# A change to a kernel

A Trainium2 kernel in raw Bass. Each change is traced through the code before it is run; then its result is given, and at the end why.

## The inputs

The reference program's inputs, by name, type and shape:

~~~text
L0_attn_x: float32 [2, 4096, 256]
L0_attn_Wq: float32 [256, 256]
L0_attn_Wk: float32 [256, 256]
L0_attn_Wv: float32 [256, 256]
L0_attn_Walpha: float32 [256, 16]
L0_attn_Wbeta: float32 [256, 16]
L0_attn_A_log: float32 [16]
L0_attn_dt_bias: float32 [16]
L0_attn_Wgate: float32 [256, 256]
L0_attn_Wout: float32 [256, 256]
L0_attn_rms_w: float32 [16]
L0_ffn_gate_w: float32 [32, 256]
L0_ffn_gate_b: float32 [32]
L0_ffn_w1: float32 [32, 257, 1024]
L0_ffn_w2: float32 [32, 1025, 256]
L0_c: float32 [2, 256]
L0_wmod: float32 [256, 1536]
L1_attn_q_w: float32 [256, 256]
L1_attn_q_b: float32 [256]
L1_attn_k_w: float32 [256, 256]
L1_attn_k_b: float32 [256]
L1_attn_v_w: float32 [256, 256]
L1_attn_v_b: float32 [256]
L1_attn_pk_w: float32 [256, 256]
L1_attn_pk_b: float32 [256]
L1_attn_pv_w: float32 [256, 256]
L1_attn_pv_b: float32 [256]
L1_ffn_gate_w: float32 [12, 256]
L1_ffn_expert_bias: float32 [12]
L1_ffn_w1: float32 [8, 512, 256]
L1_ffn_w2: float32 [8, 256, 512]
L1_c: float32 [2, 256]
L1_wmod: float32 [256, 1536]
~~~

## The kernel

This version passes the check below. Parts that the changes do not touch are left out, as marked.

~~~python
import concourse.bass as bass
from concourse import mybir
from concourse.alu_op_type import AluOpType as ALU
from contextlib import ExitStack
F32 = mybir.dt.float32
ACT = mybir.ActivationFunctionType
AX = mybir.AxisListType
AP = bass.AP
BATCH, SEQ, DIM = 2, 4096, 256
TOKENS = BATCH * SEQ
P = 128
HALVES = DIM // P
HEADS, HEAD = 16, 16
CHUNK = 16
# ... lines 15 to 17 left out
MODS = 6 * DIM
MOD_SA, MOD_CA, MOD_GA, MOD_SB, MOD_CB, MOD_GB = range(6)
START = 1
def at(signals):
    return signals + START
# ... lines 23 to 42 left out
    def __init__(self, engine, sem, start=0):
        self.engine, self.sem, self.start, self.steps = engine, sem, start, 0
# ... lines 45 to 62 left out
def build_modulation(nc, d):
    with ExitStack() as ctx:
        sb = lambda name, shape: ctx.enter_context(nc.sbuf_tensor(name, shape, F32))
        sem = Semaphores(nc, ctx, "")
# ... lines 67 to 71 left out
        out_ps = ctx.enter_context(nc.psum_tensor("mod_ps", [BATCH, 2, 4 * 512], F32))
# ... lines 73 to 75 left out
        with nc.Block() as block:
# ... lines 77 to 93 left out
            def _(act):
# ... lines 95 to 97 left out
                for l in range(2):
                    ins = act.copy(rows[:, l, :], out_ps[:, l, 0:MODS])
                    ins.then_inc(copied, 1)
# ... lines 101 to 110 left out
            def _(vec):
# ... lines 112 to 117 left out
                for m in (MOD_GA, MOD_GB):
# ... lines 119 to 125 left out
                    ins = vec.tensor_tensor(part[:, :, m, :], tmp[:, 0], tmp[:, 1], ALU.mult)
# ... lines 127 to 146 left out
def layernorm_scale(vec, seq, x, moments, scale_shift, tiles, rooted, rooted_value, out=None):
# ... lines 148 to 154 left out
def layernorm_steps(vec, seq, x, stats, moments, scale_shift, tiles, rooted, rooted_value, variances_ready, variances_value, out=None):
# ... lines 156 to 160 left out
TILES_OF_GROUP = CHUNK
PAIRS = CHUNK * CHUNK * HEADS
UNITS, WIDTH = 4, 64
# ... lines 164 to 168 left out
def build_delta_chunks(nc, d, gamma_last):
# ... lines 170 to 172 left out
    with ExitStack() as ctx:
        sb = lambda name, shape: ctx.enter_context(nc.sbuf_tensor(name, shape, F32))
        ps = lambda name, shape: ctx.enter_context(nc.psum_tensor(name, shape, F32))
        sem = Semaphores(nc, ctx, "dc_")
        weights = sb("dc_weights", [P, HALVES, PROJ])
        ident = sb("dc_ident", [P, P])
# ... lines 179 to 208 left out
        h_ready, turned, hT_ready, projected, copied, gate_ready, gate_out = map(sem, (
# ... lines 210 to 221 left out
        TURNS = 2 * T
        QK_STORES = 1 + UNITS
        PAIRED = TILES_OF_GROUP // 2
        tile_rows = lambda dram, tile: dram.rearrange("(i p) f -> i p f", p=P)[bass.ds(tile, 1)].rearrange("a p f -> (a p) f")
        sem.start()
        with nc.Block() as block:
            @block.sync
            def _(sync):
                sync.dma_start(weights[:, :, :], d["w_proj"].rearrange("(k p) n -> p k n", p=P)).then_inc(consts, 16)
                sync.dma_start(ident[:, :], d["ident"]).then_inc(consts, 16)
# ... lines 232 to 234 left out
                def load_tiles(before):
                    sync.wait_ge(out_done, at((before + 1) * 48))
                    for n in range(TILES_OF_GROUP):
                        i, tile, pair = n % 2, before * TILES_OF_GROUP + n, before * PAIRED + n // 2
                        sync.wait_ge(tile_solved[i], at(pair))
                        sync.dma_start(inverse[i][:, :, :].rearrange("p h t -> p (h t)"), tile_rows(d["inverse"], tile)).then_inc(tile_in[i], 16)
                        sync.dma_start(sides[i][:, :, :].rearrange("p a f -> p (a f)"), tile_rows(d["vk"], tile)).then_inc(tile_in[i], 16)
                def load_rows(g):
                    sync.wait_ge(turned, at(g * TURNS))
# ... lines 244 to 246 left out
                def group(g, before, more):
# ... lines 248 to 256 left out
                    for u in range(UNITS):
                        sync.dma_start(unit_rows(d["k"], u, g * P, P), qk[:, :, DIM + unit_column(u):DIM + unit_column(u) + WIDTH]).then_inc(qk_stored, 16)
# ... lines 259 to 275 left out
            def _(pe):
                pe.wait_ge(consts, at(80))
                def turn(g, n):
                    if n == 0:
                        pe.wait_ge(h_ready, at(g + 1))
                    if n >= 2:
                        pe.wait_ge(hT_ready, at(g * TURNS + n - 1))
                    else:
                        pe.wait_ge(hT_ready, at(g * TURNS))
                        pe.wait_ge(last_copied, at(g))
                    for k in range(HALVES):
                        mm = pe.transpose(tr_ps[n % 2][:, k * P:(k + 1) * P], h[:, n % T, k * P:(k + 1) * P], ident[:, :])
                    mm.then_inc(turned, 1)
                def project(g, n, solved):
                    pe.wait_ge(hT_ready, at(g * TURNS + n + 1))
                    i, j = n % 2, n % T
                    if n < T:
                        parts = (qk_ps, 0, 512), (ab_ps, 1024, PROJ)
                        pe.wait_ge(copied, at((g * T + j - 1) * 2 if j >= 2 else g * T * 2))
                        if j < 2 and solved is not None:
                            pe.wait_ge(tile_copied[i], at(solved * PAIRED))
# ... lines 297 to 304 left out
                def solve_tiles(before, projections):
                    pe.wait_ge(copied, at(projections * T * 2))
                    for n in range(TILES_OF_GROUP):
                        i, pair = n % 2, before * PAIRED + n // 2
                        pe.wait_ge(tile_copied[i], at(pair))
                        pe.wait_ge(tile_in[i], at((pair + 1) * 32))
                        pe.wait_ge(blocks_ready[i], at(pair + 1))
# ... lines 312 to 315 left out
                def group(g, before):
                    turn(g, 0)
                    for n in range(TURNS):
                        if n + 1 < TURNS:
                            turn(g, n + 1)
# ... lines 321 to 324 left out
                    pe.wait_ge(hT_ready, at((g + 1) * TURNS))
                    for k in range(HALVES):
                        mm = pe.transpose(tr_ps[0][:, k * P:(k + 1) * P], last[:, k * 8:(k + 1) * 8, :].rearrange("p h j -> p (h j)"), ident[:, :])
# ... lines 328 to 333 left out
            def _(act):
                act.wait_ge(consts, at(80))
                act.activation(rate[:, 1, :], rate[:, 0, :], ACT.Exp).then_inc(rate_ready, 1)
                def solve_tiles(before):
                    for n in range(TILES_OF_GROUP + 1):
                        if n < TILES_OF_GROUP:
                            i, pair = n % 2, before * PAIRED + n // 2
                            act.wait_ge(tile_solved[i], at(pair))
                            act.wait_ge(tile_in[i], at((pair + 1) * 32))
                            for c in range(TILE_CHUNKS):
                                ins = act.activation(blocks[i][:, :, c, :], inverse[i][:, :, :], ACT.Copy, scale=chunk_mask[:, c:c + 1])
                            ins.then_inc(blocks_ready[i], 1)
                        if n > 0:
                            m = n - 1
                            i, pair = m % 2, before * PAIRED + m // 2
                            act.wait_ge(tile_out[i], at(pair * 16))
                            act.wait_ge(tile_solved[i], at(pair + 1))
                            act.copy(vw[i][:, :, :].rearrange("p a f -> p (a f)"), qk_ps[i][:, :]).then_inc(tile_copied[i], 1)
                            act.wait_ge(tile_copied[i], at(pair + 1))
                            act.dma_start(tile_rows(d["vw"], before * TILES_OF_GROUP + m), vw[i][:, :, :].rearrange("p a f -> p (a f)")).then_inc(tile_out[i], 16)
                def project(g, half):
                    for j in range(T + 1):
                        n = half * T + j
                        if j < T:
                            act.wait_ge(turned, at(g * TURNS + n + 1))
                            act.wait_ge(projected, at(g * TURNS + n - 1 if n >= 2 else g * TURNS))
                            act.copy(hT[n % 2][:, :, :].rearrange("p k t -> p (k t)"), tr_ps[n % 2][:, 0:2 * P]).then_inc(hT_ready, 1)
                        if j > 0:
                            i = j - 1
                            act.wait_ge(projected, at(g * TURNS + n))
                            if half == 0:
                                act.copy(qk[:, i, :], qk_ps[i % 2][:, :]).then_inc(copied, 1)
                                act.copy(ab[:, i, :], ab_ps[i % 2][:, 0:AB]).then_inc(copied, 1)
                            else:
                                if i == 0:
                                    act.wait_ge(out_done, at(g * 48))
                                act.copy(vk[:, i, 0:DIM], vg_ps[i % 2][:, 0:DIM]).then_inc(v_copied, 1)
                                act.wait_ge(gate_out[i % 2], at((g * (T // 2) + i // 2) * 16))
                                act.copy(gate[i % 2][:, :], vg_ps[i % 2][:, DIM:2 * DIM]).then_inc(gate_ready, 1)
# ... lines 373 to 375 left out
                def group(g, before, more):
# ... lines 377 to 383 left out
                    act.activation(small[:, EZ, :], small[:, AZ, :], ACT.Exp, scale=-1.0).then_inc(z_exp, 1)
                    project(g, 1)
                    act.wait_ge(dt_ready, at(g + 1))
                    act.activation(small[:, ALPHA, :], small[:, DT, :], ACT.Exp, scale=-1.0).then_inc(z_exp, 1)
# ... lines 388 to 391 left out
                    act.copy(gamma_last[:, :, bass.ds(g * P, P)], tr_ps[0][:, 0:2 * P].rearrange("p (k c) -> p k c", k=HALVES)).then_inc(last_copied, 1)
                    if more:
                        root(g + 1)
                root(0)
                group(0, None, more=True)
                with act.Fori(1, GROUPS - 1) as g:
                    group(g, g - 1, more=True)
                group(GROUPS - 1, GROUPS - 2, more=False)
# ... lines 400 to 404 left out
            def _(vec):
# ... lines 406 to 412 left out
                def normalize(seq, g):
# ... lines 414 to 417 left out
                    seq.done(vec.tensor_tensor(h[:, :, :], h[:, :, :], mod[:, 1:2, :].broadcast_to([P, T, DIM]), ALU.mult))
                    seq.wait()
                    seq.tell(vec.tensor_tensor(h[:, :, :], h[:, :, :], mod[:, 0:1, :].broadcast_to([P, T, DIM]), ALU.add), h_ready, g + 1)
                def group(g, more):
# ... lines 422 to 425 left out
                    for a in range(2):
# ... lines 427 to 430 left out
                        ins = vec.tensor_reduce(norms[:, 0, a, :], scratch[:, :].rearrange("p (n e) -> p n e", e=HEAD), AX.X, ALU.add)
                        if a == 0:
                            seq.done(ins)
                        else:
                            seq.tell(ins, norms_ready, g + 1)
# ... lines 436 to 438 left out
                    seq.tell(vec.tensor_tensor(sm(Z), ab[:, :, 0:HEADS], dt_bias[:, :].unsqueeze(1).broadcast_to([P, T, HEADS]), ALU.add), z_ready, g + 1)
# ... lines 440 to 469 left out
                    seq.tell(vec.tensor_tensor(sm(DT), sm(DT), rate[:, 1:2, :].broadcast_to([P, T, HEADS]), ALU.mult), dt_ready, g + 1)
# ... lines 471 to 488 left out
                    seq.done(vec.tensor_tensor(sm(GAMMA), view(decay[:, :], [1, T], [T, HEADS]),
                                               sm(ALPHA)[:, 0:1, :].broadcast_to([P, T, HEADS]), ALU.mult))
# ... lines 491 to 504 left out
                    if more:
# ... lines 506 to 517 left out
                    for r in range(1, T - 1):
# ... lines 519 to 525 left out
                        ins = vec.tensor_tensor(rest, rest, product, ALU.add)
                        if r == T - 2:
                            seq.tell(ins, solved_ready, g + 1)
                        else:
                            seq.done(ins)
                    seq.wait()
                    vec.wait_ge(v_copied, at((g + 1) * T))
                    seq.tell(vec.tensor_tensor(heads_of(vk, 0), heads_of(vk, 0), spread(sm(BETA), HEAD), ALU.mult), vk_out_ready, g + 1)
                    return seq.steps
                first = Chain(vec, order)
                normalize(first, 0)
                assert first.steps == NORM_STEPS, first.steps
                assert group(0, more=True) == VEC_STEPS
                with vec.Fori(1, GROUPS - 1) as g:
                    group(g, more=True)
                group(GROUPS - 1, more=False)
BATCH_TILES = SEQ // P
def build_state_scan(nc, d, gamma_last):
    N = TILE_CHUNKS
    with ExitStack() as ctx:
        sb = lambda name, shape: ctx.enter_context(nc.sbuf_tensor("ss_" + name, shape, F32))
        ps = lambda name, shape: ctx.enter_context(nc.psum_tensor("ss_" + name, shape, F32))
        sem = Semaphores(nc, ctx, "ss_")
        both = range(2)
        ident = sb("ident", [P, P])
        block_mask = sb("block_mask", [P, WIDTH])
        wq_rows = [sb(f"wq_rows{i}", [P, BATCH, 2, DIM]) for i in both]
        k_rows = [sb(f"k_rows{i}", [P, BATCH, N, WIDTH]) for i in both]
        u_rows = [sb(f"u_rows{i}", [P, BATCH, N, WIDTH]) for i in both]
        solved = [sb(f"solved{i}", [P, BATCH, N, WIDTH]) for i in both]
# ... lines 556 to 563 stand in the diff
        consts, cleared = map(sem, ("consts", "cleared"))
        rows_in = [sem(f"rows_in{i}") for i in both]
        out_done = [sem(f"out_done{i}") for i in both]
        turned, wq_ready, gammas_ready = map(sem, ("turned", "wq_ready", "gammas_ready"))
        state_read = [sem(f"state_read{b}") for b in range(BATCH)]
# ... lines 569 to 575 stand in the diff
        vw_c = d["vw"].rearrange("(b i c t) f -> b i t c f", b=BATCH, c=N, t=CHUNK)
# ... lines 577 to 583 stand in the diff
            return slice(u // HALVES * WIDTH, (u // HALVES + 1) * WIDTH)
        def tile_chunks(dram, u, b, tile):
            return dram[u, :, bass.ds(tile * N + b * (CHUNKS // BATCH), N), :]
        sem.start()
        with nc.Block() as block:
            @block.sync
            def _(sync):
                sync.dma_start(ident[:, :], d["ident"]).then_inc(consts, 16)
                sync.dma_start(block_mask[:, :], d["block_mask"]).then_inc(consts, 16)
                sync.wait_ge(cleared, at(4))
                def load(tile, i):
                    for b in range(BATCH):
                        sync.dma_start(wq_rows[i][:, b, 0, :], vw_v[b, bass.ds(tile, 1), :, DIM:2 * DIM].rearrange("a p f -> (a p) f")).then_inc(rows_in[i], 16)
                        sync.dma_start(wq_rows[i][:, b, 1, :], q_v[b, bass.ds(tile, 1), :, :].rearrange("a p f -> (a p) f")).then_inc(rows_in[i], 16)
                        for u in range(UNITS):
                            sync.dma_start(k_rows[i][rows_of(u), b, :, :], tile_chunks(d["k"], u, b, tile)).then_inc(rows_in[i], 16)
                            sync.dma_start(u_rows[i][rows_of(u), b, :, :],
                                           vw_c[b, bass.ds(tile, 1), :, :, unit_column(u):unit_column(u) + WIDTH].rearrange("a t c f -> (a t) c f")).then_inc(rows_in[i], 16)
                def store(tile, i):
                    for b in range(BATCH):
                        for u in range(UNITS):
                            sync.dma_start(tile_chunks(d["u"], u, b, tile), solved[i][u * QUAD:u * QUAD + CHUNK, b, :, :]).then_inc(out_done[i], 16)
                            sync.dma_start(tile_chunks(d["qs"], u, b, tile), solved[i][u * QUAD + CHUNK:(u + 1) * QUAD, b, :, :]).then_inc(out_done[i], 16)
                def tile_pair(ii, more):
                    for i in both:
                        tile = ii * 2 + i
                        for b in range(BATCH):
                            sync.wait_ge(state_written[b], at((tile + 1) * N))
                        if more:
                            load(tile + 2, i)
                        store(tile, i)
                for i in both:
                    load(i, i)
                with sync.Fori(0, PAIR - 1) as ii:
                    tile_pair(ii, more=True)
                tile_pair(PAIR - 1, more=False)
                for i in both:
                    sync.wait_ge(out_done[i], at(PAIR * STORES))
# ... lines 622 to 639 stand in the diff
                                for u in range(UNITS):
# ... lines 641 to 667 stand in the diff
                        act.wait_ge(gammas_ready, at((tile + 1) * BATCH))
                        for c in range(N):
# ... lines 670 to 681 stand in the diff
            @block.vector
            def _(vec):
                for i in both:
                    vec.memset(u_rows[i][:, :, :, :], 0.0).then_inc(cleared, 1)
                    vec.memset(wq[i][:, :, :, :, :], 0.0).then_inc(cleared, 1)
                for b in range(BATCH):
                    vec.memset(state[b][:, :, :], 0.0).then_inc(state_ready[b], 1)
                vec.wait_ge(consts, at(32))
                def take_gammas(tile, i, used):
# ... lines 691 to 696 stand in the diff
                        vec.wait_ge(rows_in[i], at((ii + 1) * LOADS))
                        vec.wait_ge(out_done[i], at(ii * STORES))
                        for c in range(N):
# ... lines 700 to 715 stand in the diff
BATCH_TILES = SEQ // P
def flat(tile):
    return tile.rearrange("p t f -> p (t f)")
def build_delta_outputs(nc, d):
    T = CHUNK
    LATE = T // 2
    VEC_STEPS = 13
    FIRST_LOADS = 16 * (1 + 2 * UNITS)
    with ExitStack() as ctx:
        sb = lambda name, shape: ctx.enter_context(nc.sbuf_tensor("do_" + name, shape, F32))
        ps = lambda name, shape: ctx.enter_context(nc.psum_tensor("do_" + name, shape, F32))
        sem = Semaphores(nc, ctx, "do_")
        ident = sb("ident", [P, P])
        w_out = sb("w_out", [P, HALVES, DIM])
        rms_w = sb("rms_w", [P, HEAD])
        both = range(2)
        u = [sb(f"u{i}", [P, T, DIM]) for i in both]
        o = [sb(f"o{i}", [P, T, DIM]) for i in both]
        qkd = [sb(f"qkd{i}", [P, PAIRS]) for i in both]
        gate = [sb(f"gate{i}", [P, T, DIM]) for i in both]
        x = [sb(f"x{i}", [P, T, DIM]) for i in both]
        ga = [sb(f"ga{i}", [P, DIM]) for i in both]
        scratch = [sb(f"scratch{i}", [P, T * DIM]) for i in both]
        rms = sb("rms", [P, 2, T * HEADS])
        oT = [sb(f"oT{i}", [P, HALVES, P]) for i in range(2)]
        gated = [sb(f"gated{i}", [P, DIM]) for i in range(2)]
        tr_ps = [ps(f"tr_ps{i}", [P, 512]) for i in range(2)]
        late_ps = ps("late_ps", [P, LATE * DIM])
        y_ps = [ps(f"y_ps{i}", [P, 512]) for i in range(2)]
        consts, order, gate_silu, gate_scaled, rms_ready, rms_rooted, o_ready = map(sem, (
            "consts", "order", "gate_silu", "gate_scaled", "rms_ready", "rms_rooted", "o_ready"))
        turned, oT_ready, projected, y_used, x_ready = map(sem, ("turned", "oT_ready", "projected", "y_used", "x_ready"))
        first_in, rows_in, x_out = ([sem(f"{n}{i}") for i in both] for n in ("first_in", "rows_in", "x_out"))
        product_ready, summed = sem("product_ready"), sem("summed")
        sem.start()
        with nc.Block() as block:
            @block.sync
            def _(sync):
                sync.dma_start(ident[:, :], d["ident"]).then_inc(consts, 16)
                sync.dma_start(w_out[:, :, :], d["w_out"].rearrange("(k p) n -> p k n", p=P)).then_inc(consts, 16)
                sync.dma_start(rms_w[:, :], d["rms_w"].partition_broadcast(P)).then_inc(consts, 16)
                def load(g):
                    i = g % 2
                    sync.dma_start(qkd[i][:, :], chunk_rows(d["qkd"], g)).then_inc(first_in[i], 16)
                    for tile, name in ((u, "u"), (o, "qs")):
                        for n in range(UNITS):
                            sync.dma_start(tile[i][:, :, unit_column(n):unit_column(n) + WIDTH], unit_rows(d[name], n, g * P, P)).then_inc(first_in[i], 16)
                    sync.dma_start(flat(gate[i][:, :, :]), chunk_rows(d["gate"], g)).then_inc(rows_in[i], 16)
                    if g >= 2:
                        sync.wait_ge(x_out[i], at(g // 2 * 16))
                    sync.dma_start(flat(x[i][:, :, :]), chunk_rows(d["x"], g)).then_inc(rows_in[i], 16)
                    sync.dma_start(ga[i][:, :], mod_row(d, 0, g, MOD_GA)).then_inc(rows_in[i], 16)
# ... lines 768 to 777 left out
            def _(act):
                with act.Fori(0, GROUPS // 2) as r:
                    for parity in both:
                        g = r * 2 + parity
                        act.wait_ge(rows_in[parity], at((r + 1) * 48))
# ... lines 783 to 785 left out
                        for j in range(T):
                            act.wait_ge(turned, at(g * T + j + 1))
                            act.wait_ge(projected, at(g * T + j - 1 if j >= 2 else g * T))
                            act.copy(flat(oT[j % 2][:, :, :]), tr_ps[j % 2][:, 0:2 * P]).then_inc(oT_ready, 1)
            @block.gpsimd
            def _(pool):
                pool.wait_ge(consts, at(48))
                with pool.Fori(0, GROUPS // 2) as r:
                    for parity in both:
# ... lines 795 to 797 left out
                        pool.tensor_tensor(rows, rows, rms_w[:, :].unsqueeze(1).broadcast_to([P, T * HEADS, HEAD]), ALU.mult).then_inc(gate_scaled, 1)
            @block.tensor
            def _(pe):
                pe.wait_ge(consts, at(48))
                with pe.Fori(0, GROUPS // 2) as r:
                    for parity in both:
                        g = r * 2 + parity
                        for lag in range(T):
                            pe.wait_ge(product_ready, at(g * T + lag + 1))
                            for t in range(T - LATE, T, 2):
# ... lines 808 to 811 left out
                                mm = pe.matmul(late_ps[:, to:to + (2 - skip) * DIM], ident[:, :], scratch[lag % 2][:, (t + skip - lag) * DIM:(t + 2 - lag) * DIM],
                                               start=(lag == 0), stop=(lag == t + 1), skip_group_check=True)
                            mm.then_inc(summed, 1)
                        pe.wait_ge(o_ready, at(g + 1))
                        for j in range(T + 1):
                            if j < T:
                                pe.wait_ge(oT_ready, at(g * T + j - 1 if j >= 2 else g * T))
                                for k in range(HALVES):
                                    mm = pe.transpose(tr_ps[j % 2][:, k * P:(k + 1) * P], o[parity][:, j, k * P:(k + 1) * P], ident[:, :])
                                mm.then_inc(turned, 1)
# ... lines 822 to 829 left out
            def _(vec):
                vec.wait_ge(consts, at(48))
                with vec.Fori(0, GROUPS // 2) as r:
                    for parity in both:
# ... lines 834 to 864 left out
                        vec.wait_ge(rows_in[parity], at((r + 1) * 48))
# ... lines 866 to 874 left out
def build_token_choice(nc, d, merged, chosen):
    T = CHUNK
    VEC_STEPS = 41
    with ExitStack() as ctx:
        sb = lambda name, shape: ctx.enter_context(nc.sbuf_tensor("tc_" + name, shape, F32))
        ps = lambda name, shape: ctx.enter_context(nc.psum_tensor("tc_" + name, shape, F32))
        sem = Semaphores(nc, ctx, "tc_")
        ident = sb("ident", [P, P])
# ... lines 883 to 885 left out
        both = range(2)
# ... lines 887 to 900 left out
        consts, order, var_ready, rooted, h_ready, turned, hT_ready = map(sem, (
            "consts", "order", "var_ready", "rooted", "h_ready", "turned", "hT_ready"))
        routed, logits_out, peak_ready, exp_done, chosen_ready, chosen_turned, chosen_copied, summed, merged_out = map(sem, (
            "routed", "logits_out", "peak_ready", "exp_done", "chosen_ready", "chosen_turned", "chosen_copied", "summed", "merged_out"))
        rows_in = [sem(f"rows_in{i}") for i in both]
        Q = 4
        sem.start()
        with nc.Block() as block:
            @block.sync
            def _(sync):
                sync.dma_start(ident[:, :], d["ident"]).then_inc(consts, 16)
                sync.dma_start(gate_w[:, :, :], d["gate0_wT"].rearrange("(k p) n -> p k n", p=P)).then_inc(consts, 16)
                sync.dma_start(gate_b[:, :], d["gate0_b"]).then_inc(consts, 16)
                for g in range(GROUPS):
                    i = g % 2
                    if g >= 2:
                        sync.wait_ge(turned, at((g - 1) * T))
                    sync.dma_start(flat(hm[i][:, :, :]), chunk_rows(d["x1"], g)).then_inc(rows_in[i], 16)
                    for n, m in enumerate((MOD_SB, MOD_CB)):
                        sync.dma_start(mod[i][:, n, :], mod_row(d, 0, g, m)).then_inc(rows_in[i], 16)
            @block.tensor
            def _(pe):
                pe.wait_ge(consts, at(48))
                with pe.Fori(0, GROUPS // 2) as r:
                    for parity in both:
                        g = r * 2 + parity
                        pe.wait_ge(h_ready, at(g + 1))
                        for j in range(T + 1):
                            if j < T:
                                pe.wait_ge(hT_ready, at(g * T + j - 1 if j >= 2 else g * T))
                                for k in range(HALVES):
                                    mm = pe.transpose(tr_ps[j % 2][:, k * P:(k + 1) * P], hm[parity][:, j, k * P:(k + 1) * P], ident[:, :])
                                mm.then_inc(turned, 1)
# ... lines 934 to 943 left out
                for b in range(BATCH):
                    pe.wait_ge(chosen_ready, at(b + 1))
                    for gg in range(GROUPS_PER_BATCH):
# ... lines 947 to 949 left out
                        for j in range(T):
                            mm = pe.transpose(ch_ps[n % 2][:, j * EXPERTS:(j + 1) * EXPERTS],
                                              chosen[:, b, gg * P * T + j:(gg + 1) * P * T:T], ident[0:EXPERTS, 0:EXPERTS])
                        mm.then_inc(chosen_turned, 1)
                for b in range(BATCH):
                    pe.wait_ge(chosen_copied, at((b + 1) * GROUPS_PER_BATCH))
                    for k in range(HALVES):
                        tiles = GROUPS_PER_BATCH * T
                        for n in range(tiles):
                            gg, j = b * GROUPS_PER_BATCH + n // T, n % T
                            mm = pe.matmul(mg_ps[:, b, k, :], h[:, gg, j, k * P:(k + 1) * P], chosen_T[:, gg * T + j, :],
                                           start=(n == 0), stop=(n == tiles - 1), skip_group_check=True)
                mm.then_inc(summed, 1)
            @block.scalar
            def _(act):
                act.wait_ge(consts, at(48))
                with act.Fori(0, GROUPS // 2) as r:
                    for parity in both:
# ... lines 968 to 970 left out
                        for j in range(T):
                            act.wait_ge(turned, at(g * T + j + 1))
                            act.wait_ge(routed, at(g * T + j - 1 if j >= 2 else g * T))
                            act.copy(flat(hT[j % 2][:, :, :]), tr_ps[j % 2][:, 0:2 * P]).then_inc(hT_ready, 1)
# ... lines 975 to 983 left out
                for n in range(GROUPS):
                    act.wait_ge(chosen_turned, at(n + 1))
                    act.copy(chosen_T[:, n * T:(n + 1) * T, :].rearrange("p t e -> p (t e)"), ch_ps[n % 2][:, :]).then_inc(chosen_copied, 1)
                act.wait_ge(summed, at(1))
                for b in range(BATCH):
                    for k in range(HALVES):
                        act.copy(merged[:, k, :, b], mg_ps[:, b, k, :]).then_inc(merged_out, 1)
                act.wait_ge(merged_out, at(BATCH * HALVES))
            @block.vector
            def _(vec):
                with vec.Fori(0, GROUPS // 2) as r:
                    for parity in both:
# ... lines 996 to 998 left out
                        vec.wait_ge(rows_in[parity], at((r + 1) * 48))
# ... lines 1000 to 1022 left out
def build_experts(nc, d, merged, expert_out):
    DEPTH = 4
    with ExitStack() as ctx:
        sb = lambda name, shape: ctx.enter_context(nc.sbuf_tensor("ex_" + name, shape, F32))
        ps = lambda name, shape: ctx.enter_context(nc.psum_tensor("ex_" + name, shape, F32))
        sem = Semaphores(nc, ctx, "ex_")
        ident = sb("ident", [P, P])
# ... lines 1030 to 1049 left out
        with nc.Block() as block:
            @block.sync
            def _(sync):
                sync.dma_start(ident[:, :], d["ident"]).then_inc(consts, 16)
# ... lines 1054 to 1103 left out
            def _(act):
                with act.Fori(0, ROUNDS) as r:
                    for i in range(DEPTH):
                        act.wait_ge(w1_done, at(r * DEPTH + i - 1 if i >= 2 else r * DEPTH))
                        act.copy(picked[:, i % 2, :, :], merged[:, :, bass.ds(r * DEPTH + i, 1), :].rearrange("p k a b -> p k (a b)")).then_inc(picked_ready, 1)
# ... lines 1109 to 1135 left out
def build_scatter(nc, d, chosen, expert_out):
    T = CHUNK
    with ExitStack() as ctx:
        sb = lambda name, shape: ctx.enter_context(nc.sbuf_tensor("sc_" + name, shape, F32))
        ps = lambda name, shape: ctx.enter_context(nc.psum_tensor("sc_" + name, shape, F32))
        sem = Semaphores(nc, ctx, "sc_")
# ... lines 1142 to 1148 left out
        rows_in = [sem(f"rows_in{i}") for i in range(2)]
# ... lines 1150 to 1153 left out
        with nc.Block() as block:
            @block.sync
            def _(sync):
                with sync.Fori(0, ROUNDS) as r:
                    for i in range(2):
                        g = r * 2 + i
                        sync.wait_ge(x_out[i], at(r * 16))
                        sync.dma_start(flat(x[i][:, :, :]), chunk_rows(d["x1"], g)).then_inc(rows_in[i], 16)
                        sync.dma_start(gb[i][:, :], mod_row(d, 0, g, MOD_GB)).then_inc(rows_in[i], 16)
# ... lines 1163 to 1169 left out
            def _(act):
                with act.Fori(0, ROUNDS) as r:
                    for i in range(2):
                        g = r * 2 + i
                        act.wait_ge(summed, at(r * 2 * PAIRS_OF_TILES))
                        act.copy(weights[i][:, :], chosen[:, :, :].rearrange("e b s -> e (b s)")[:, bass.ds(g * (P * T), P * T)]).then_inc(copied, 1)
                        act.copy(outs[i][:, :], expert_out[:, bass.ds(r, 1), :].rearrange("e b f -> e (b f)")).then_inc(copied, 1)
# ... lines 1177 to 1190 left out
            def _(vec):
                with vec.Fori(0, ROUNDS) as r:
                    for i in range(2):
                        g = r * 2 + i
                        vec.wait_ge(rows_in[i], at((r + 1) * 32))
                        for jj in range(PAIRS_OF_TILES):
                            n = g * PAIRS_OF_TILES + jj
                            vec.wait_ge(summed, at(n + 1))
                            vec.tensor_tensor(gated[jj % 2][:, :, :], y_ps[jj % 2][:, :, :], gb[i][:, :].unsqueeze(1).broadcast_to([P, 2, DIM]), ALU.mult).then_inc(y_used, 1)
# ... lines 1200 to 1204 left out
STEP = NT * P
# ... lines 1206 to 1211 left out
TILES = TOKENS // P
PICKS = 2
# ... lines 1214 to 1232 left out
def build_window_attention(nc, d, logits):
# ... lines 1234 to 1237 left out
    with ExitStack() as ctx:
        sb = lambda name, shape, dt=F32: ctx.enter_context(nc.sbuf_tensor("wa_" + name, shape, dt))
        ps = lambda name, shape: ctx.enter_context(nc.psum_tensor("wa_" + name, shape, F32))
        sem = Semaphores(nc, ctx, "wa_")
        ident = sb("ident", [P, P])
# ... lines 1243 to 1251 left out
        both = range(2)
# ... lines 1253 to 1290 left out
        turned, hT_ready, wide_done, wide_out, carried, v_done, v_used, o_done, o_used = map(sem, (
# ... lines 1292 to 1300 left out
        with nc.Block() as block:
            @block.sync
            def _(sync):
                for tile, name in ((ident, "ident"), (ones, "ones"), (means, "means"), (nears, "nears"), (col_bias, "col_bias"),
                                   (band, "band"), (keep, "keep")):
# ... lines 1306 to 1344 left out
            def _(pe):
                pe.wait_ge(consts, at(CONSTS))
                pe.wait_ge(cleared, at(CLEARED))
                def turn(it, i):
                    pe.wait_ge(v_used, at(it * NT))
                    pe.wait_ge(h_ready, at(it + 1))
                    for n in range(NT // 2):
                        pe.wait_ge(hT_ready, at(it * (NT // 2) + n))
                        for k in range(HALVES):
                            for t in range(2):
                                mm = pe.transpose(tr_ps[:, (k * 2 + t) * P:(k * 2 + t + 1) * P], h[i][:, n * 2 + t, k * P:(k + 1) * P], ident[:, :])
                        mm.then_inc(turned, 1)
# ... lines 1357 to 1446 left out
            def _(act):
# ... lines 1448 to 1455 left out
                def copy_h3(it):
                    for n in range(NT // 2):
                        act.wait_ge(h3_turned, at(it * (NT // 2) + n + 1))
                        act.copy(h3T[:, :, n * 2 * P:(n + 1) * 2 * P], tr_ps[:, :].rearrange("p (k t) -> p k t", k=HALVES)).then_inc(h3T_ready, 1)
                def copy_turned(it):
                    for n in range(NT // 2):
                        act.wait_ge(turned, at(it * (NT // 2) + n + 1))
                        act.copy(hT[:, :, n * 2 * P:(n + 1) * 2 * P], tr_ps[:, :].rearrange("p (k t) -> p k t", k=HALVES)).then_inc(hT_ready, 1)
                def carry(it, i):
                    act.copy(phT[:, :, 0:1], phT[:, :, STEP:STEP + 1]).then_inc(carried, 1)
                    act.copy(kT[i][:, :, 0:WINDOW], kT[1 - i][:, :, STEP:STEP + WINDOW]).then_inc(carried, 1)
                    act.wait_ge(carried, at((it + 1) * 2))
                def copy_wide(it, i, n):
                    act.wait_ge(wide_done, at(it * WIDE + n + 1))
                    m = n % 2
                    if n < 2:
                        ins = act.copy(phT[:, m, 1:1 + STEP], wide_ps[m][:, :])
                    else:
                        which = (n - 2) // 2
                        to = (qT[i][:, m, :], kT[i][:, m, WINDOW:WINDOW + STEP], pT[i][:, m, :])[which]
                        ins = act.activation(to, wide_ps[m][:, :], ACT.Identity, bias=col_bias[:, which, m:m + 1])
                    ins.then_inc(wide_out, 1)
# ... lines 1478 to 1482 left out
                def step(it, i, r, front, norm):
# ... lines 1484 to 1490 left out
                    for j in range(NT):
                        act.wait_ge(probs_turned, at(it * NT + j + 1))
                        act.copy(probs_T[j % 2][:, :, :].rearrange("p c q -> p (c q)"), pt_ps[:, 0:2 * P]).then_inc(probs_T_ready, 1)
# ... lines 1494 to 1657 left out
def build_slots(nc, d, route):
    E = FFN_EXPERTS
    logits, shares, pass_w, slots, tile_expert = (route[n] for n in ("logits", "shares", "pass_w", "slots", "tile_expert"))
    with ExitStack() as ctx:
        sb = lambda name, shape, dt=F32: ctx.enter_context(nc.sbuf_tensor("sl_" + name, shape, dt))
        ps = lambda name, shape: ctx.enter_context(nc.psum_tensor("sl_" + name, shape, F32))
        sem = Semaphores(nc, ctx, "sl_")
        before = sb("before", [P, P])
# ... lines 1666 to 1672 left out
        pair = sb("pair", [P, PICKS, TILES])
# ... lines 1674 to 1798 left out
        sb = lambda name, shape, dt=F32: ctx.enter_context(nc.sbuf_tensor("dp_" + name, shape, dt))
        sem = Semaphores(nc, ctx, "dp_")
# ... lines 1801 to 1844 left out
def build_slot_experts(nc, d, route):
    tile_expert = route["tile_expert"]
    N = 2
    with ExitStack() as ctx:
        sb = lambda name, shape, dt=F32: ctx.enter_context(nc.sbuf_tensor("se_" + name, shape, dt))
        ps = lambda name, shape: ctx.enter_context(nc.psum_tensor("se_" + name, shape, F32))
        sem = Semaphores(nc, ctx, "se_")
        ident = sb("ident", [P, P])
# ... lines 1853 to 1868 left out
        both = range(2)
        ROUNDS = SLOT_TILES // (2 * N)
        sem.start()
        with nc.Block() as block:
# ... lines 1873 to 1881 left out
            def _(pe):
# ... lines 1883 to 1917 left out
                def round_of(r, last):
                    for i in both:
                        turn, more = (r * 2 + i) * N, not (last and i == 1)
# ... lines 1921 to 1932 left out
            def _(act):
                with act.Fori(0, ROUNDS) as r:
                    for i in both:
                        turn = (r * 2 + i) * N
# ... lines 1937 to 1945 left out
            def _(vec):
                with vec.Fori(0, ROUNDS) as r:
                    for i in range(2):
                        turn = (r * 2 + i) * N
# ... lines 1950 to 1966 left out
def build_combine(nc, d, route):
    slots, shares, pass_w = route["slots"], route["shares"], route["pass_w"]
    VEC_STEPS, PREPARE_STEPS = 30, 2
    with ExitStack() as ctx:
        sb = lambda name, shape, dt=F32: ctx.enter_context(nc.sbuf_tensor("cb_" + name, shape, dt))
        sem = Semaphores(nc, ctx, "cb_")
        both = range(2)
# ... lines 1974 to 1980 left out
        rows_in = [sem(f"rows_in{i}") for i in both]
# ... lines 1982 to 2052 left out
        sb = lambda name, shape, dt=F32: ctx.enter_context(nc.sbuf_tensor("mx_" + name, shape, dt))
# ... lines 2054 to 2078 left out
def constants():
# ... lines 2080 to 2088 left out
    tables = {
        "ident": np.eye(P),
        "block_mask": np.tile(np.kron(np.eye(WIDTH // HEAD), np.ones((HEAD, HEAD))), (P // WIDTH, 1)),
# ... lines 2092 to 2147 left out
~~~

## The check

Each version is built for the chip and then run in the instruction-level simulator with its race detector on. The run must end, and the outputs must be finite and agree with the reference within bounds. A version can fail by a data race, a semaphore race, a deadlock, NaN or inf, wrong values, a read of memory that it has not written, or a refusal by the build. The simulator fills memory that was never written with NaN and refuses most reads of bytes that still belong to an earlier tile. The race detector takes semaphore waits and drains, with what follows from them, as order. Queue order serves between TensorE's matmuls and transposes, except in the row-tile case below; on another engine it does not order a compute instruction's write after an earlier compute instruction's read, whatever the distance. It also counts as data races, when nothing orders them, two engines on one PSUM bank and 32-partition quadrant, reads included; two matmuls from different row tiles of one tiling mode into one bank and quadrant; and two Pool instructions in which different Q7 cores both read or both write the same 16 partitions, the cores being counted from each operand's start partition. A wait on an engine's compute instruction covers its earlier compute instructions. Most reads of SBUF or PSUM bytes last written under another tensor's name are refused, padding included.

## Change 1, to the kernel above

~~~diff
--- before.py
+++ after.py
@@ -556,8 +556,6 @@
         wq = [sb(f"wq{i}", [P, BATCH, UNITS, N, 2 * CHUNK]) for i in both]
         gammas = [sb(f"gammas{i}", [P, BATCH, HALVES, N]) for i in both]
         state = [sb(f"state{b}", [P, HALVES, WIDTH]) for b in range(BATCH)]
-        decayed = [sb(f"decayed{b}", [P, HALVES, WIDTH]) for b in range(BATCH)]
-        update = [sb(f"update{b}", [P, HALVES, WIDTH]) for b in range(BATCH)]
         turn_ps = [ps(f"turn_ps{b}", [P, 2, HALVES, P]) for b in range(BATCH)]
         read_ps = [ps(f"read_ps{b}", [P, 512]) for b in range(BATCH)]
         write_ps = [ps(f"write_ps{b}", [P, HALVES, 512]) for b in range(BATCH)]
@@ -569,7 +567,7 @@
         u_ready = [sem(f"u_ready{b}") for b in range(BATCH)]
         state_written = [sem(f"state_written{b}") for b in range(BATCH)]
         state_ready = [sem(f"state_ready{b}") for b in range(BATCH)]
-        masked = [sem(f"masked{b}") for b in range(BATCH)]
+        primed = sem("primed")
         decay_ready = [sem(f"decay_ready{b}") for b in range(BATCH)]
         vw_v = d["vw"].rearrange("(b i p) f -> b i p f", b=BATCH, p=P)
         q_v = d["q"].rearrange("(b i p) f -> b i p f", b=BATCH, p=P)
@@ -577,7 +575,8 @@
         PAIR = BATCH_TILES // 2
         LOADS = (2 + 2 * UNITS) * BATCH * 16
         STORES = 2 * UNITS * BATCH * 16
-        TURN_AT = N // 2
+        COPY_AT, TAKE_AT = (N // 2, N // 2 + 1), N // 2 + 2
+        TURNS = BATCH * 2 * HALVES // (N // 2)
         def rows_of(u):
             return slice(u * QUAD, u * QUAD + CHUNK)
         def side_of(u):
@@ -622,18 +621,19 @@
             @block.tensor
             def _(pe):
                 pe.wait_ge(consts, at(32))
-                def turn(tile, i, pair):
-                    pe.wait_ge(rows_in[i], at((pair + 1) * LOADS))
-                    pe.wait_ge(wq_ready, at(tile * BATCH))
-                    for b in range(BATCH):
-                        for a in range(2):
-                            for k in range(HALVES):
-                                mm = pe.transpose(turn_ps[b][:, a, k, :], wq_rows[i][:, b, a, k * P:(k + 1) * P], ident[:, :])
-                        mm.then_inc(turned, 1)
+                def turn(tile, i, pair, c):
+                    if c == 0:
+                        pe.wait_ge(rows_in[i], at((pair + 1) * LOADS))
+                        pe.wait_ge(wq_ready, at(tile * (2 * BATCH)))
+                    for n in range(c * TURNS, (c + 1) * TURNS):
+                        b, a, k = n // (2 * HALVES), n // HALVES % 2, n % HALVES
+                        mm = pe.transpose(turn_ps[b][:, a, k, :], wq_rows[i][:, b, a, k * P:(k + 1) * P], ident[:, :])
+                        if n % (2 * HALVES) == 2 * HALVES - 1:
+                            mm.then_inc(turned, 1)
                 def tile_pair(ii, more):
                     for i in both:
                         tile = ii * 2 + i
-                        pe.wait_ge(wq_ready, at((tile + 1) * BATCH))
+                        pe.wait_ge(wq_ready, at((tile + 1) * (2 * BATCH)))
                         for c in range(N):
                             for b in range(BATCH):
                                 pe.wait_ge(state_ready[b], at(tile * N + c + 1))
@@ -641,27 +641,32 @@
                                     k = u % HALVES
                                     mm = pe.matmul(read_ps[b][u * QUAD:(u + 1) * QUAD, 0:WIDTH], wq[i][:, b, u, c, :], state[b][:, k, :], start=True, stop=True, skip_group_check=True)
                                 mm.then_inc(state_read[b], 1)
-                            if c == TURN_AT and (more or i == 0):
-                                turn(tile + 1, 1 - i, ii + i)
                             for b in range(BATCH):
+                                pe.wait_ge(decay_ready[b], at(tile * N + c + 1))
                                 pe.wait_ge(u_ready[b], at(tile * N + c + 1))
                                 for u in range(UNITS):
                                     k = u % HALVES
-                                    mm = pe.matmul(write_ps[b][side_of(u), k, 0:WIDTH], k_rows[i][rows_of(u), b, c, :], solved[i][rows_of(u), b, c, :], start=True, stop=True, skip_group_check=True)
+                                    mm = pe.matmul(write_ps[b][side_of(u), k, 0:WIDTH], k_rows[i][rows_of(u), b, c, :], solved[i][rows_of(u), b, c, :], start=False, stop=True, skip_group_check=True)
                                 mm.then_inc(state_written[b], 1)
-                turn(0, 0, 0)
+                            if c < N // 2 and (more or i == 0):
+                                turn(tile + 1, 1 - i, ii + i, c)
+                for b in range(BATCH):
+                    pe.wait_ge(state_ready[b], at(1))
+                    for k in range(HALVES):
+                        mm = pe.matmul(write_ps[b][:, k, 0:WIDTH], ident[:, :], state[b][:, k, :], start=True, stop=True, skip_group_check=True)
+                mm.then_inc(primed, 1)
+                for c in range(N // 2):
+                    turn(0, 0, 0, c)
                 with pe.Fori(0, PAIR - 1) as ii:
                     tile_pair(ii, more=True)
                 tile_pair(PAIR - 1, more=False)
             @block.scalar
             def _(act):
-                def copy_turned(tile, i):
-                    for b in range(BATCH):
-                        act.wait_ge(turned, at(tile * BATCH + b + 1))
-                        for u in range(0, UNITS, HALVES):
-                            for a in range(2):
-                                ins = act.copy(wq[i][side_of(u), b, u:u + HALVES, :, a * CHUNK:(a + 1) * CHUNK], turn_ps[b][side_of(u), a, :, :].rearrange("p k (c t) -> p k c t", c=N))
-                        ins.then_inc(wq_ready, 1)
+                def copy_turned(tile, i, b):
+                    act.wait_ge(turned, at(tile * BATCH + b + 1))
+                    for a in range(2):
+                        ins = act.copy(wq[i][side_of(0), b, 0:HALVES, :, a * CHUNK:(a + 1) * CHUNK], turn_ps[b][side_of(0), a, :, :].rearrange("p k (c t) -> p k c t", c=N))
+                    ins.then_inc(wq_ready, 1)
                 def tile_pair(ii, more):
                     for i in both:
                         tile = ii * 2 + i
@@ -670,12 +675,14 @@
                             for b in range(BATCH):
                                 act.wait_ge(state_ready[b], at(tile * N + c + 1))
                                 for k in range(HALVES):
-                                    ins = act.activation(decayed[b][:, k, :], state[b][:, k, :], ACT.Copy, scale=gammas[i][:, b, k, c:c + 1])
+                                    ins = act.activation(write_ps[b][:, k, 0:WIDTH], state[b][:, k, :], ACT.Copy, scale=gammas[i][:, b, k, c:c + 1])
                                 ins.then_inc(decay_ready[b], 1)
-                            if c == TURN_AT and (more or i == 0):
-                                copy_turned(tile + 1, 1 - i)
+                            if c in COPY_AT and (more or i == 0):
+                                copy_turned(tile + 1, 1 - i, COPY_AT.index(c))
                 act.wait_ge(cleared, at(4))
-                copy_turned(0, 0)
+                for b in range(BATCH):
+                    copy_turned(0, 0, b)
+                act.wait_ge(primed, at(1))
                 with act.Fori(0, PAIR - 1) as ii:
                     tile_pair(ii, more=True)
                 tile_pair(PAIR - 1, more=False)
@@ -691,6 +698,11 @@
                     for b in range(BATCH):
                         vec.wait_ge(decay_ready[b], at(used * N))
                         vec.tensor_copy(gammas[i][:, b, :, :], gamma_last[:, :, bass.ds(tile * N + b * (CHUNKS // BATCH), N)]).then_inc(gammas_ready, 1)
+                def copy_turned(tile, i, b):
+                    vec.wait_ge(turned, at(tile * BATCH + b + 1))
+                    for a in range(2):
+                        ins = vec.tensor_copy(wq[i][side_of(HALVES), b, HALVES:UNITS, :, a * CHUNK:(a + 1) * CHUNK], turn_ps[b][side_of(HALVES), a, :, :].rearrange("p k (c t) -> p k c t", c=N))
+                    ins.then_inc(wq_ready, 1)
                 def tile_pair(ii, more):
                     for i in both:
                         tile = ii * 2 + i
@@ -700,16 +712,17 @@
                             for b in range(BATCH):
                                 vec.wait_ge(state_read[b], at(tile * N + c + 1))
                                 vec.tensor_tensor(solved[i][:, b, c, :], u_rows[i][:, b, c, :], read_ps[b][:, 0:WIDTH], ALU.subtract).then_inc(u_ready[b], 1)
-                            if c == TURN_AT and (more or i == 0):
+                            if c == TAKE_AT and (more or i == 0):
                                 take_gammas(tile + 1, 1 - i, tile)
                             for b in range(BATCH):
                                 vec.wait_ge(state_written[b], at(tile * N + c + 1))
-                                vec.tensor_tensor(update[b][:, :, :], write_ps[b][:, :, 0:WIDTH],
-                                                  block_mask[:, :].unsqueeze(1).broadcast_to([P, HALVES, WIDTH]), ALU.mult).then_inc(masked[b], 1)
-                                vec.wait_ge(decay_ready[b], at(tile * N + c + 1))
-                                vec.wait_ge(masked[b], at(tile * N + c + 1))
-                                vec.tensor_tensor(state[b][:, :, :], update[b][:, :, :], decayed[b][:, :, :], ALU.add).then_inc(state_ready[b], 1)
+                                vec.tensor_tensor(state[b][:, :, :], write_ps[b][:, :, 0:WIDTH],
+                                                  block_mask[:, :].unsqueeze(1).broadcast_to([P, HALVES, WIDTH]), ALU.mult).then_inc(state_ready[b], 1)
+                            if c in COPY_AT and (more or i == 0):
+                                copy_turned(tile + 1, 1 - i, COPY_AT.index(c))
                 take_gammas(0, 0, 0)
+                for b in range(BATCH):
+                    copy_turned(0, 0, b)
                 with vec.Fori(0, PAIR - 1) as ii:
                     tile_pair(ii, more=True)
                 tile_pair(PAIR - 1, more=False)
~~~

### Trace

1. Hunks in order.
- Allocation: `decayed` and `update` go.
- Semaphores: `masked` (two) goes, `primed` comes.
- Constants: `TURN_AT` becomes `COPY_AT, TAKE_AT`, and `TURNS` is new.
- PE turn: `turn` is split over chunks, with its wait scaled to `2 * BATCH`.
- PE loop: the write matmuls take `start=False` and wait on `decay_ready`; `turn` moves behind them; a priming matmul into `write_ps` is added.
- ACT: `copy_turned` handles one `b` and only `side_of(0)`; the decay goes into `write_ps`; a wait on `primed` is added.
- Vector: a `copy_turned` for `side_of(HALVES)` is added; `take_gammas` moves; mask and add become one multiply from `write_ps` into `state`.

2. Numbers. The transposes put 128 tokens into chunks of 16, so N = 8. Then `COPY_AT` = (4, 5), `TAKE_AT` = 6, and `TURNS` = 2*2*2/4 = 2. PSUM allocation is untouched: `turn_ps` is [P, 2, 2, 128], one bank per b; `read_ps` is one per b; `write_ps` is two per b, one per k. That makes eight banks. SBUF only shrinks.

3. Does `start=False` add onto what ScalarE wrote? The Trainium skill's PSUM page says that VectorE and ScalarE writes neither set nor clear the written bits, and that a matmul without the first flag adds where the bit is set and overwrites elsewhere. The bits therefore have to be set beforehand. Priming: `pe.matmul(write_ps[b][:, k, 0:WIDTH], ident[:, :], state[b][:, k, :], start=True, ...)`, M = 128, covers all four quadrants and columns 0:64 of each of the four banks. The later write matmuls use exactly `0:WIDTH` on `side_of(u)`. Would another first-flag matmul clear those bits? `read_ps` and `turn_ps` lie in other banks, and no other matmul in this function targets `write_ps`. The bits stay set for the whole run, so each of the 256 chunks adds to the ScalarE seed. The same page warns that a nonzero seed is unsafe where bits may be clear; here they are known to be set.

4. Does priming read defined data? It waits `pe.wait_ge(state_ready[b], at(1))`, which the memset of `state[b]` signals, and `consts` at 32 covers `ident`. The first ACT write into `write_ps` follows `act.wait_ge(primed, at(1))`; the increment is on the last matmul (b = 1, k = 1) and covers the other three. PE never waits on ACT before that increment, so no cycle arises there.

5. `write_ps[b]` in the loop, chunk c, tile t.
- ACT waits `state_ready[b]` at 8t+c+1, writes both banks, and increments `decay_ready[b]`.
- PE waits `decay_ready[b]` at 8t+c+1 and `u_ready[b]`, adds, and increments `state_written[b]`.
- Vector waits `state_written[b]` at 8t+c+1, multiplies into `state[b]`, and increments `state_ready[b]` to 8t+c+2.
- ACT's next write needs that value.

At t = 0, c = 0 the memset supplies 1; at t = 3, c = 4 all three waits ask for 29; at the last, t = 31, c = 7, for 256. The three engines take strict turns on each bank, so no bank conflict arises.

6. `state[b]`: vector no longer waits on `decay_ready` before overwriting it. Could ACT still be reading? PE's write waits `decay_ready[b]` for this chunk, and vector waits for that write. The read matmuls precede the write matmuls on PE, and vector also waited on `state_read[b]`. Both readers are finished by then.

7. Row tiles on the write matmuls: u = 0..3 use rows at 32u. u = 0 goes to partitions 0:64 of bank 0, u = 1 to 0:64 of bank 1, u = 2 to 64:128 of bank 0, u = 3 to 64:128 of bank 1. No two row tiles share a bank and quadrant. The full-height priming matmul is separated from them by `primed`, then `decay_ready`.

8. Values. Old: update*mask + gamma*state. New: (gamma*state + update)*mask. `block_mask` is made by kron of an identity with ones, so it holds 0 and 1, and `state` is zero or already masked. The two forms are equal apart from summation detail. The vector multiply has one PSUM input and one SBUF input, which the rule of at most one PSUM tensor allows. ScalarE writes fp32 to PSUM, which is legal.

9. Split transposes. c = 0 gives n = 0, 1 (b0, a0); c = 1 gives n = 2, 3 (b0, a1), incrementing `turned`; c = 2 and 3 do b1 and increment at n = 7. Two increments per tile match `at(tile * BATCH + b + 1)`. In tile 0 copies of tile 1 wait for 3 and 4 signals, after the startup's 2. The copies run at c = 4 and 5, behind PE's c = 1 and c = 3, on which they wait, and PE asks for `wq_ready` only at the next tile's start. No cycle. The last tile (`more` false, i = 1) skips turn, copy and gammas alike.

10. `wq_ready` now takes increments from two engines: is a wait ambiguous? Per tile there are four, ACT b0, b1 and vector b0, b1. PE waits for 4(t+1) at the start of tile t, and that total needs all four of every tile through t. Tile t+1's copies need `turned` increments that PE issues only after this wait. The wait in `turn(t+1)` at c = 0 asks the same 4(t+1), so all previous `turn_ps` reads are done before the overwrite.

11. `turn_ps` readers: ACT takes partitions 0:64, vector 64:128, different quadrants, which the Trainium skill's PSUM page reports as clean. While they read b0, PE may fill b1, another bank.

12. `wq` writes on vector after vector's own memset: is queue order the only thing between them? `cleared` at 4 releases sync's loads, which give `rows_in[0]`, which PE awaits before `turned`, which vector awaits. The memsets are ordered by that chain. Refills of `wq[1 - i]` in tile t follow PE's reads in tile t-1, since the awaited `turned` comes later on PE. The ACT and vector halves, `0:HALVES` on 0:64 and `HALVES:UNITS` on 64:128, are the old loop's two u values; the zero blocks remain.

13. Earlier `rows_in` wait: at c = 0 of tile t PE needs tile t+1's rows. Sync loads those after `state_written` reaches 8t, already met, or at startup. pair = ii+i selects the right load of slot 1-i (t = 2: ii = 1, two loads; t = 3: slot 0, three loads). Reloading `wq_rows` follows the whole tile that was turned from it.

14. `take_gammas` at c = 6 waits `decay_ready[b]` at 8t, freeing `gammas[1 - i]` from tile t-1; ACT needs it only in tile t+1. Startup: vector's `copy_turned(0, 0, b)` needs only PE's initial turns, which follow priming, which needs only memsets and constants.

15. Weighing: no fault remains standing. The riskiest new access is the `start=False` accumulation onto ScalarE's data, closed by the `start=True` priming over 0:WIDTH of every bank and by `pe.wait_ge(decay_ready[b], ...)`. The forecast is a pass; the residue is how strictly the simulator treats such a seeded accumulation.

Verdict before the run: it passes the check (chance of passing: 90 in 100).

### Result

The version passed the check.

## Why change 1 passed

A near version failed with a data race:

~~~text
PsumBankConflict: PSUM bank conflict (core 0): Activation READ(ss_turn_ps0) and the earlier PE WRITE(ss_turn_ps0) both use PSUM bank 0, partitions 0-31, and nothing orders them: the earlier instruction is PE instruction #1692 and engine Activation is only synchronized with PE instructions through #1690.
Prior Instruction I-5850 :  PE Matmult out=[dt.float32@ss_turn_ps0_set+384:[[512, 128], [1, 128]]] in=[dt.float32@ss_ident_set:[[128, 128], [1, 128]], dt.float32@ss_wq_rows0_set+384:[[1024, 128], [1, 128]]] start_tensor_calc=True stop_tensor_calc=True is_transpose=True tile_size=(128, 128) tile_position=(0, 0)  update:S[ss_turned]++1
[cut]
~~~

From that version to this one:

~~~diff
--- before.py
+++ after.py
@@ -629,5 +629,5 @@
                         b, a, k = n // (2 * HALVES), n // HALVES % 2, n % HALVES
                         mm = pe.transpose(turn_ps[b][:, a, k, :], wq_rows[i][:, b, a, k * P:(k + 1) * P], ident[:, :])
-                        if n % HALVES == HALVES - 1:
+                        if n % (2 * HALVES) == 2 * HALVES - 1:
                             mm.then_inc(turned, 1)
                 def tile_pair(ii, more):
@@ -664,7 +664,7 @@
             def _(act):
                 def copy_turned(tile, i, b):
-                    act.wait_ge(turned, at((tile * BATCH + b) * 2 + 1))
-                    for u in range(0, UNITS, HALVES):
-                        ins = act.copy(wq[i][side_of(u), b, u:u + HALVES, :, 0:CHUNK], turn_ps[b][side_of(u), 0, :, :].rearrange("p k (c t) -> p k c t", c=N))
+                    act.wait_ge(turned, at(tile * BATCH + b + 1))
+                    for a in range(2):
+                        ins = act.copy(wq[i][side_of(0), b, 0:HALVES, :, a * CHUNK:(a + 1) * CHUNK], turn_ps[b][side_of(0), a, :, :].rearrange("p k (c t) -> p k c t", c=N))
                     ins.then_inc(wq_ready, 1)
                 def tile_pair(ii, more):
@@ -700,7 +700,7 @@
                         vec.tensor_copy(gammas[i][:, b, :, :], gamma_last[:, :, bass.ds(tile * N + b * (CHUNKS // BATCH), N)]).then_inc(gammas_ready, 1)
                 def copy_turned(tile, i, b):
-                    vec.wait_ge(turned, at((tile * BATCH + b) * 2 + 2))
-                    for u in range(0, UNITS, HALVES):
-                        ins = vec.tensor_copy(wq[i][side_of(u), b, u:u + HALVES, :, CHUNK:2 * CHUNK], turn_ps[b][side_of(u), 1, :, :].rearrange("p k (c t) -> p k c t", c=N))
+                    vec.wait_ge(turned, at(tile * BATCH + b + 1))
+                    for a in range(2):
+                        ins = vec.tensor_copy(wq[i][side_of(HALVES), b, HALVES:UNITS, :, a * CHUNK:(a + 1) * CHUNK], turn_ps[b][side_of(HALVES), a, :, :].rearrange("p k (c t) -> p k c t", c=N))
                     ins.then_inc(wq_ready, 1)
                 def tile_pair(ii, more):
~~~

The shared bank `turn_ps[b]` was the easiest place to break. It holds 2 × 2 × 128 fp32, one whole bank, and the change splits its transposes over chunks and gives it two readers.

Two points keep it right. `if n % (2 * HALVES) == 2 * HALVES - 1:` signals `turned` only after the fourth transpose into the bank. `side_of(0)` on Activation and `side_of(HALVES)` on Vector then keep the readers on different quadrants. Refilling waits for `at(tile * (2 * BATCH))` on `wq_ready`.

The near version signalled after each pair, and Activation started on the first signal. The message names the PE write at `ss_turn_ps0_set+384`, which is a = 1, k = 1, as #1692, while Activation was synchronized only through #1690. That is likely the transpose a = 0, k = 1, which carried the first signal. Disjoint columns did not help. The deciding rule, one bank and quadrant for one engine at a time, is in the check's text, the PSUM page and the message.

Each near-version reader also took both halves of the partitions, so Activation and Vector reads could meet in one bank and quadrant; the message does not report that pair.

The seeded sum holds through the `start=True` priming matmuls, which set the bits of all four `write_ps` banks, and the `decay_ready` wait.

The trace in hindsight. The forecast was right. Steps 9 and 11 close the risk that the near version hit: the signal comes at n = 3 and n = 7, after all four transposes of a bank, and the readers hold partitions 0:64 and 64:128. Step 10 adds the refill wait at 4(t+1). Step 3 closes the accumulation onto ScalarE's data, and the pass settles for the simulator the doubt left in step 15 about that seed; on a chip it is not run. Recounted: 29 at t = 3, c = 4; 256 at the end; pair 1 and 2 for t = 2 and 3. No deciding step rests on left-out lines.

To carry over. When transposes into one PSUM bank are spread out or shared by two reading engines, check that the signal comes after the last write into the bank, not the last write of the columns read, and that the readers take different quadrants, unless waits or drains, with what follows from them, order those accesses.
